# A change to a kernel

A Trainium2 kernel in raw Bass for eight cores. Each change is traced through the code before it is run; then its result is given, and at the end why.

## The inputs

From the reference program:

~~~python
kernel_name = 'mk_seq_postln_d1_jaxref_2048_64ac91'
~~~

The reference program's inputs, by name, type and shape, before any split over the cores:

~~~text
L0_attn_x: float32 [1, 8192, 2048]
L0_attn_Wq: float32 [2048, 2048]
L0_attn_Wk: float32 [2048, 2048]
L0_attn_Wv: float32 [2048, 2048]
L0_attn_Wo: float32 [2048, 2048]
L0_attn_dog_params: float32 [32, 7]
L0_attn_sinks: float32 [32]
L0_ffn_weight: float32 [2048, 2048]
L0_ffn_lora_A: float32 [8, 16, 2048]
L0_ffn_lora_B: float32 [8, 2048, 16]
L0_ffn_router_w: float32 [8, 2048]
~~~

## The kernel

This version passes the check below.

~~~python
import numpy as np
import contextlib
import collections
import concourse.bass as bass
import concourse.mybir as mybir
from concourse.bass_utils import run_bass_kernel_spmd
F32 = mybir.dt.float32
BF16 = mybir.dt.bfloat16
ALU = mybir.AluOpType
ACT = mybir.ActivationFunctionType
NCORES = 8
DM = 2048
TOWN = 1024
TALL = 1536
NPAIR = 16
NI = 16
BIG = 1.0e30
HUGE = 3.0e38
EPS = 1e-5
SCALE = 64 ** -0.5
SQ2 = float(np.sqrt(2.0))
GW = 768
ENGINE_SEM = {"T": "sT", "V": "sV", "S": "sS", "G": "sG"}
DMA_RING = {"Y": [f"dY{i}" for i in range(12)], "G": [f"dG{i}" for i in range(8)]}
ALL_SEMS = list(ENGINE_SEM.values()) + DMA_RING["Y"] + DMA_RING["G"]
class Plan:
    def __init__(self):
        self.queue = {e: [] for e in "TVSGY"}
        self.value = {s: 0 for s in ALL_SEMS}
        self.waited = {e: {} for e in "TVSGY"}
        self.turn = {"Y": 0, "G": 0}
    def put(self, eng, fn, after=(), mark=False, dma=False):
        after = [t for t in after if t is not None]
        signal = None
        if dma:
            ring = DMA_RING[eng]
            sem = ring[self.turn[eng] % len(ring)]
            self.turn[eng] += 1
            if self.value[sem]:
                after.append((sem, self.value[sem]))
            self.value[sem] += 16
            signal = (sem, 16)
        elif mark:
            sem = ENGINE_SEM[eng]
            self.value[sem] += 1
            signal = (sem, 1)
        waits = []
        for s, v in after:
            if eng == "T" and s == "sT":
                continue
            if self.waited[eng].get(s, 0) < v:
                self.waited[eng][s] = v
                waits.append((s, v))
        self.queue[eng].append((fn, waits, signal))
        return (signal[0], self.value[signal[0]]) if signal else None
    def emit(self, block, sems):
        def runner(items):
            def run(eng):
                for fn, waits, signal in items:
                    for s, v in waits:
                        eng.wait_ge(sems[s], v)
                    ins = fn(eng)
                    if signal is not None:
                        ins.then_inc(sems[signal[0]], signal[1])
            return run
        block.tensor(runner(self.queue["T"]))
        block.vector(runner(self.queue["V"]))
        block.scalar(runner(self.queue["S"]))
        block.gpsimd(runner(self.queue["G"]))
        block.sync(runner(self.queue["Y"]))
class Feed:
    def __init__(self):
        self.work = collections.deque()
        self.debt = 0.0
    def add(self, name, gen):
        self.work.append((name, gen))
    def one(self):
        try:
            self.debt -= next(self.work[0][1])
        except StopIteration:
            self.work.popleft()
    def run(self, cols):
        self.debt += cols
        while self.work and self.debt > 0:
            self.one()
        if not self.work:
            self.debt = 0.0
    def until(self, names):
        while any(name in names for name, _ in self.work):
            self.one()
    def drain(self):
        while self.work:
            self.one()
        self.debt = 0.0
def build_program(nc):
    x_in = nc.dram_tensor("xt", [3 * 128, NI * 512], F32, kind="ExternalInput")
    xr_in = nc.dram_tensor("xr", [TOWN, DM], F32, kind="ExternalInput")
    wq_in = nc.dram_tensor("wq", [NPAIR * 128, NI * 128], F32, kind="ExternalInput")
    wk_in = nc.dram_tensor("wk", [NPAIR * 128, NI * 128], F32, kind="ExternalInput")
    wv_in = nc.dram_tensor("wv", [8 * 128, NI * 256], F32, kind="ExternalInput")
    wo_in = nc.dram_tensor("wo", [4 * 128, NI * 512], F32, kind="ExternalInput")
    wt_in = nc.dram_tensor("wt", [4 * 128, NI * 512], F32, kind="ExternalInput")
    ar_in = nc.dram_tensor("ar", [128, NI * 136], F32, kind="ExternalInput")
    bt_in = nc.dram_tensor("bt", [128, DM], F32, kind="ExternalInput")
    dog_in = nc.dram_tensor("dog", [32, 8], F32, kind="ExternalInput")
    snk_in = nc.dram_tensor("snk", [128, 32], F32, kind="ExternalInput")
    cid_in = nc.dram_tensor("cid", [32, 4], F32, kind="ExternalInput")
    y_out = nc.dram_tensor("y", [TOWN, DM], F32, kind="ExternalOutput")
    g_dram = nc.dram_tensor("gscr", [2 * 32, GW], F32, kind="Internal")
    NB = 106400
    sb = nc.alloc_sbuf_tensor("sb", [128, NB], BF16)
    sf = sb.bitcast(F32)
    NF = NB // 2
    top = [0]
    def take(n):
        off = top[0]
        top[0] += (n + 15) // 16 * 16
        assert top[0] <= NB, top[0]
        return off
    XT = [take(8192) for _ in range(3)]
    AT = take(16384)
    WO0 = take(8192)
    LATE0 = top[0]
    WK, WQ = [0, 0], [0, 0]
    WK[0], WQ[0] = take(2048), take(2048)
    WK[1], WQ[1] = take(2048), take(2048)
    WV = [take(4096) for _ in range(2)]
    LATE1 = top[0]
    KT = [take(1536) for _ in range(2)]
    QT = [take(1024) for _ in range(2)]
    VS = [take(3072) for _ in range(2)]
    PB = [take(642) for _ in range(6)]
    PT = [[take(2560) for _ in range(2)] for _ in range(2)]
    BI = [[take(2 * 642) for _ in range(2)] for _ in range(2)]
    HB = [[take(2 * 512) for _ in range(2)] for _ in range(2)]
    SX = [take(2 * 642) for _ in range(4)]
    LATE2 = top[0]
    IDB = take(128)
    NSK = take(2 * 32)
    STA = [take(2 * 8) for _ in range(4)]
    LNS = [take(2 * 32) for _ in range(8)]
    DGP = SX[3]
    SETUP = PT[0][0]
    WO = [WO0] + XT
    R1 = [WV[0], WK[0], WV[1], WK[1]] + [LATE1 + 4096 * t for t in range(4)]
    WT = [LATE1 + 16384, WO0, XT[0], XT[1]]
    ART = LATE1 + 16384 + 8192
    BTT = ART + 2176
    YB = [BTT + 2048, BTT + 4096]
    SCX = [YB[1] + 2048 + 128 * k for k in range(4)]
    SCT = [SCX[3] + 128 + 128 * k for k in range(8)]
    RTS = [SCT[7] + 128 + 128 * k for k in range(2)]
    assert LATE0 + 16384 <= LATE1 and RTS[1] + 128 <= LATE2
    def b(off, *dims, row=0, rows=128):
        return bass.AP(sb, row * NB + off, [[NB, rows]] + [list(d) for d in dims])
    def f(off, *dims, row=0, rows=128):
        return bass.AP(sf, row * NF + off // 2, [[NF, rows]] + [list(d) for d in dims])
    ctx = contextlib.ExitStack()
    psP = [ctx.enter_context(nc.psum_tensor(f"psP{i}", [128, 512], F32)) for i in range(2)]
    psT = [ctx.enter_context(nc.psum_tensor(f"psT{i}", [128, 1024], BF16)) for i in range(2)]
    psS = [ctx.enter_context(nc.psum_tensor(f"psS{i}", [128, 1024], F32)) for i in range(2)]
    sems = {s: ctx.enter_context(nc.semaphore(s)) for s in ALL_SEMS}
    def p(t, off, *dims, row=0, rows=128):
        pitch = 512 if t is psP[0] or t is psP[1] else 1024
        return bass.AP(t, row * pitch + off, [[pitch, rows]] + [list(d) for d in dims])
    plan = Plan()
    put = plan.put
    def load_cast(dst, src, row0, cols, width, after=(), c0=0):
        return put("G", lambda g: g.dma_start(
            out=b(dst, [1, width]),
            in_=bass.AP(src, row0 * cols + c0, [[cols, 128], [1, width]])),
            after=after, dma=True)
    wk_tok, wq_tok, wv_tok = {}, {}, {}
    wk_done, wq_done, wv_done = {}, {}, {}
    x_tok = [[None] * 4 for _ in range(3)]
    def load_wk(pr):
        wk_tok[pr] = load_cast(WK[pr % 2], wk_in, pr * 128, NI * 128, 2048,
                               after=[wk_done.get(pr - 2)])
    def load_wq(pr):
        wq_tok[pr] = load_cast(WQ[pr % 2], wq_in, pr * 128, NI * 128, 2048,
                               after=[wq_done.get(pr - 2)])
    def load_wv(g):
        wv_tok[g] = load_cast(WV[g % 2], wv_in, g * 128, NI * 256, 4096,
                              after=[wv_done.get(g - 2)])
    def load_x(blk):
        for q in range(4):
            x_tok[blk][q] = load_cast(XT[blk] + q * 2048, x_in, blk * 128, NI * 512, 2048,
                                      c0=q * 2048)
    t_dog = put("Y", lambda y: y.dma_start(out=f(DGP, [1, 8], rows=32), in_=dog_in.ap()),
                dma=True)
    t_cid = put("Y", lambda y: y.dma_start(out=f(DGP + 16, [1, 4], rows=32), in_=cid_in.ap()),
                dma=True)
    t_snk = put("Y", lambda y: y.dma_start(out=f(NSK, [1, 32]), in_=snk_in.ap()), dma=True)
    load_wk(0)
    load_x(0)
    load_wv(0)
    load_x(1)
    load_wq(0)
    regs = {}
    def fill_zero(g):
        regs["zero"] = g.alloc_register("fillzero")
        return g.reg_mov(regs["zero"], 0.0)
    put("G", fill_zero)
    t_i0 = put("G", lambda g: g.memset(b(IDB, [1, 128]), 1.0), mark=True)
    t_id = put("G", lambda g: g.affine_select(
        b(IDB, [1, 128]), b(IDB, [1, 128]), [[-1, 128]], ALU.is_equal, regs["zero"],
        base=0, channel_multiplier=1), after=[t_i0], mark=True)
    DST, TA, TB, GG, GH = [SETUP + 2 * GW * k for k in range(5)]
    t_dst = put("G", lambda g: g.iota(f(DST, [1, GW], rows=32), [[-1, GW]], base=639,
                                      channel_multiplier=0,
                                      allow_small_or_imprecise_dtypes=True), mark=True)
    load_wk(1)
    load_x(2)
    load_wq(1)
    load_wv(1)
    def col(k, n=1, step=1):
        return f(DGP + 2 * k, [step, n], rows=32)
    def vop(fn, *after):
        return put("V", fn, after=after, mark=True)
    def sop(fn, *after):
        return put("S", fn, after=after, mark=True)
    t_neg = vop(lambda v: v.tensor_scalar_mul(f(NSK, [1, 32]), f(NSK, [1, 32]), -1.0), t_snk)
    z = col(1, 2, 3)
    mu = col(2, 2, 3)
    az, ez, dz, eq, lz, sp, ac, nb_, na1, ncc, flg = (
        col(12, 2), col(14, 2), col(16, 2), col(18, 2), col(20, 2), col(22, 2), col(24, 2),
        col(26, 2), col(28), col(29), col(30))
    t = vop(lambda v: v.tensor_scalar_mul(az, z, -1.0), t_dog)
    t = vop(lambda v: v.tensor_tensor(az, az, z, ALU.min), t)
    t = sop(lambda s: s.activation(ez, az, ACT.Exp), t)
    t = vop(lambda v: v.tensor_scalar_add(dz, ez, 1.0), t)
    tl = sop(lambda s: s.activation(lz, dz, ACT.Ln), t)
    t = vop(lambda v: v.tensor_scalar_add(dz, dz, -1.0), t, tl)
    t = vop(lambda v: v.tensor_single_scalar(eq, dz, 0.0, ALU.is_equal), t)
    t = vop(lambda v: v.tensor_tensor(dz, dz, eq, ALU.add), t)
    t = vop(lambda v: v.tensor_tensor(lz, lz, eq, ALU.add), t, tl)
    t = vop(lambda v: v.reciprocal(dz, dz), t)
    t = vop(lambda v: v.tensor_tensor(lz, lz, dz, ALU.mult), t)
    t = vop(lambda v: v.tensor_tensor(lz, lz, ez, ALU.mult), t)
    t = vop(lambda v: v.scalar_tensor_tensor(out=sp, in0=z, scalar=0.0, in1=lz,
                                             op0=ALU.max, op1=ALU.add), t)
    t = vop(lambda v: v.tensor_scalar_mul(sp, sp, SQ2), t)
    t = vop(lambda v: v.reciprocal(ac, sp), t)
    t_ab = vop(lambda v: v.scalar_tensor_tensor(out=nb_, in0=mu, scalar=-1.0, in1=ac,
                                                op0=ALU.mult, op1=ALU.mult), t)
    t_n1 = vop(lambda v: v.tensor_scalar_mul(na1, col(0), -1.0), t_dog)
    t_n2 = vop(lambda v: v.tensor_scalar_mul(ncc, col(6), -1.0), t_dog)
    t_fl = vop(lambda v: v.tensor_scalar(flg, col(8), 0.0, BIG, ALU.is_equal, ALU.mult), t_cid)
    def row(off, c0=0, n=GW):
        return f(off + 2 * c0, [1, n], rows=32)
    t1 = sop(lambda s: s.activation(row(TA), row(DST), ACT.Square, bias=col(26),
                                    scale=col(24)), t_dst, t_ab)
    t1 = sop(lambda s: s.activation(row(TA), row(TA), ACT.Exp, scale=-1.0), t1)
    t2 = sop(lambda s: s.activation(row(TB), row(DST), ACT.Square, bias=col(27),
                                    scale=col(25)), t_dst, t_ab)
    t2 = sop(lambda s: s.activation(row(TB), row(TB), ACT.Exp, scale=-1.0), t2)
    t = vop(lambda v: v.tensor_scalar(row(GG), row(TA), na1, ncc, ALU.mult, ALU.add),
            t1, t_n1, t_n2)
    t = vop(lambda v: v.scalar_tensor_tensor(out=row(GG), in0=row(TB), scalar=col(3),
                                             in1=row(GG), op0=ALU.mult, op1=ALU.add), t, t2)
    t = vop(lambda v: v.memset(row(GG, 0, 128), BIG), t)
    t = vop(lambda v: v.memset(row(GG, 640, GW - 640), BIG), t)
    t_gh = vop(lambda v: v.tensor_scalar(row(GH), row(GG), flg, None, ALU.add), t, t_fl)
    t_g = [put("Y", lambda y, k=k: y.dma_start(
        out=bass.AP(g_dram, k * 32 * GW, [[GW, 32], [1, GW]]), in_=row([GG, GH][k])),
        after=[t_gh], dma=True) for k in range(2)]
    t_pz = [vop(lambda v, k=k: v.memset(p(psS[k], 640, [1, 1]), 0.0)) for k in range(2)]
    bias_tok, halo_tok = {}, {}
    ttr_last, ttr_halo_last, sink_tok = {}, {}, {}
    def load_bias(pr):
        for hh in range(2):
            h = 2 * pr + hh
            sink_tok[pr, hh] = put("S", lambda s, h=h, pr=pr, hh=hh: s.activation(
                f(BI[pr % 2][hh] + 2 * 640, [1, 1]), f(NSK + 2 * h, [1, 1]), ACT.Copy),
                after=[t_neg, ttr_last.get(pr - 2)], mark=True)
            bias_tok[pr, hh] = put("Y", lambda y, h=h, pr=pr, hh=hh: y.dma_start(
                out=f(BI[pr % 2][hh], [1, 640]),
                in_=bass.AP(g_dram, h * GW, [[1, 128], [1, 640]])),
                after=[t_g[0], ttr_last.get(pr - 2)], dma=True)
            halo_tok[pr, hh] = put("Y", lambda y, h=h, pr=pr, hh=hh: y.dma_start(
                out=f(HB[pr % 2][hh], [1, 512]),
                in_=bass.AP(g_dram, (32 + h) * GW, [[1, 128], [1, 512]])),
                after=[t_g[1], ttr_halo_last.get(pr - 2)], dma=True)
    load_bias(0)
    banks = list(psP)
    bank_free = dict.fromkeys(range(2))
    bank_ready = collections.deque(range(2))
    def next_bank():
        k = bank_ready.popleft()
        return k, banks[k]
    def release(k, tok):
        bank_free[k] = tok
        bank_ready.append(k)
        return tok
    def bank_ap(bank, *dims, rows=128):
        tens, off = bank if isinstance(bank, tuple) else (bank, 0)
        return p(tens, off, *dims, rows=rows)
    k_tok, q_tok, v_tok = {}, {}, {}
    s_last, pv_last = {}, {}
    def k_group(pr, blk):
        k, bank = next_bank()
        for i in range(NI):
            tok = put("T", lambda t, i=i: t.matmul(
                bank_ap(bank, [1, 512]), b(WK[pr % 2] + i * 128, [1, 128]),
                b(XT[blk] + i * 512, [1, 512]), start=(i == 0), stop=(i == NI - 1)),
                after=[wk_tok[pr], x_tok[blk][i // 4], bank_free[k]], mark=(i == NI - 1))
            yield 512
        wk_done[pr] = tok
        k_tok[pr, blk] = release(k, put("S", lambda s: s.activation(
            b(KT[pr % 2] + blk * 512, [1, 512]), bank_ap(bank, [1, 512]), ACT.Copy),
            after=[tok, s_last.get(pr - 2)], mark=True))
    def q_group(pr, blk):
        k, bank = next_bank()
        for i in range(NI):
            tok = put("T", lambda t, i=i: t.matmul(
                bank_ap(bank, [1, 512]), b(WQ[pr % 2] + i * 128, [1, 128]),
                b(XT[blk + 1] + i * 512, [1, 512]), start=(i == 0), stop=(i == NI - 1)),
                after=[wq_tok[pr], x_tok[blk + 1][i // 4], bank_free[k]],
                mark=(i == NI - 1))
            yield 512
        wq_done[pr] = tok
        q_tok[pr, blk] = release(k, put("S", lambda s: s.activation(
            b(QT[pr % 2] + blk * 512 + 127, [128, 4], [-1, 128]),
            bank_ap(bank, [128, 4], [1, 128]), ACT.Copy,
            scale=-SCALE), after=[tok, s_last.get(pr - 2)], mark=True))
    def v_group(g, tile):
        k, bank = next_bank()
        blk, part = tile // 4, tile % 4
        for i in range(NI):
            tok = put("T", lambda t, i=i: t.matmul(
                bank_ap(bank, [1, 256]), b(XT[blk] + i * 512 + part * 128, [1, 128]),
                b(WV[g % 2] + i * 256, [1, 256]), start=(i == 0), stop=(i == NI - 1)),
                after=[wv_tok[g], x_tok[blk][i // 4], bank_free[k]], mark=(i == NI - 1))
            yield 256
        wv_done[g] = tok
        v_tok[g, tile] = release(k, put("S", lambda s: s.activation(
            b(VS[g % 2] + tile * 256, [1, 256]), bank_ap(bank, [1, 256]), ACT.Copy),
            after=[tok, pv_last.get(2 * g - 3)], mark=True))
    steps = [(pr, n, c) for pr in range(NPAIR) for n in range(2) for c in range(4)]
    s_tok, e_tok, norm_tok, tr_tok = {}, {}, {}, {}
    at_tok = {}
    def scores(u):
        pr, n, c = steps[u]
        tile = n * 4 + c
        for part in range(2):
            for hh in range(2):
                c0, w = ((0, 512), (512, 128))[part]
                s_tok[u, hh] = put("T", lambda t, hh=hh, c0=c0, w=w: t.matmul(
                    p(psS[hh], c0, [1, w]),
                    b(QT[pr % 2] + tile * 128, [1, 128], row=64 * hh, rows=64),
                    b(KT[pr % 2] + tile * 128 + c0, [1, w], row=64 * hh, rows=64),
                    start=True, stop=True, tile_position=(64 * hh, 0)),
                    after=[k_tok[pr, n], k_tok[pr, n + 1], q_tok[pr, n], t_pz[hh],
                           ttr_tok.get((u - 1, hh))], mark=(part == 1))
        s_last[pr] = s_tok[u, 1]
    def bias_min(u, hh):
        pr, n, c = steps[u]
        st = STA[u % 4]
        sx = SX[u % 2 * 2 + hh]
        halo = (4 - c) * 128 if n == 0 else 0
        first = None
        if halo:
            first = put("V", lambda v: v.tensor_tensor_reduce(
                out=f(sx, [1, halo]), in0=p(psS[hh], 0, [1, halo]),
                in1=f(HB[pr % 2][hh], [1, halo]), scale=1.0, scalar=HUGE,
                op0=ALU.add, op1=ALU.min, accum_out=f(st + 4 * hh, [1, 1])),
                after=[s_tok[u, hh], halo_tok[pr, hh], e_tok.get((u - 2, hh))], mark=True)
            ttr_halo_last[pr] = first
        init = f(st + 4 * hh, [1, 1]) if halo else HUGE
        ttr_last[pr] = ttr_tok[u, hh] = put("V", lambda v: v.tensor_tensor_reduce(
            out=f(sx + 2 * halo, [1, 641 - halo]), in0=p(psS[hh], halo, [1, 641 - halo]),
            in1=f(BI[pr % 2][hh] + 2 * halo, [1, 641 - halo]), scale=1.0, scalar=init,
            op0=ALU.add, op1=ALU.min, accum_out=f(st + 4 * hh + 2, [1, 1])),
            after=[s_tok[u, hh], bias_tok[pr, hh], sink_tok[pr, hh], first,
                   e_tok.get((u - 2, hh))], mark=True)
    ttr_tok = {}
    def exponent(u, hh):
        st = STA[u % 4]
        e_tok[u, hh] = put("S", lambda s: s.activation(
            b(PB[u % 3 * 2 + hh], [1, 641]), f(SX[u % 2 * 2 + hh], [1, 641]), ACT.Exp,
            bias=f(st + 4 * hh + 2, [1, 1]), scale=-1.0,
            accum_out=f(st + 8 + 2 * hh, [1, 1])),
            after=[ttr_tok[u, hh], tr_tok.get((u - 3, hh))], mark=True)
    def normalise(u):
        st = STA[u % 4]
        rec = put("V", lambda v: v.reciprocal(f(st + 12, [1, 2]), f(st + 8, [1, 2])),
                  after=[e_tok[u, 0], e_tok[u, 1]], mark=True)
        for hh in range(2):
            pb = PB[u % 3 * 2 + hh]
            norm_tok[u, hh] = put("V", lambda v, hh=hh, pb=pb: v.tensor_scalar_mul(
                b(pb, [1, 640]), b(pb, [1, 640]), f(st + 12 + 2 * hh, [1, 1])),
                after=[rec, e_tok[u, hh]], mark=True)
    def transpose(u, hh):
        for k in range(5):
            tr_tok[u, hh] = put("T", lambda t, k=k: t.transpose(
                p(psT[hh], k * 128, [1, 128]), b(PB[u % 3 * 2 + hh] + k * 128, [1, 128]),
                b(IDB, [1, 128])), after=[norm_tok[u, hh], psT_free[hh], t_id],
                mark=(k == 4))
    psT_free = [None, None]
    pt_tok = {}
    def unload(u, hh):
        pr, n, c = steps[u]
        dst = b(PT[n][hh] + c * 640, [1, 640])
        src = p(psT[hh], 0, [1, 640])
        after = [tr_tok[u, hh], pv_last.get((pr - 1, n))]
        if hh == 0:
            tok = put("V", lambda v: v.tensor_copy(dst, src), after=after, mark=True)
        else:
            tok = put("S", lambda s: s.activation(dst, src, ACT.Copy), after=after, mark=True)
        pt_tok[u, hh] = psT_free[hh] = tok
    def pv(pr, n):
        g = pr // 2
        u = pr * 8 + n * 4
        k, bank = next_bank()
        ready = [pt_tok[u + c, hh] for c in range(4) for hh in range(2)]
        for kb in (3, 4, 2, 5, 1, 6, 0, 7):
            c0, c1 = max(0, kb - 4), min(3, kb)
            for hh in range(2):
                tok = put("T", lambda t, hh=hh, kb=kb, c0=c0, c1=c1: t.matmul(
                    p(bank, c0 * 128, [1, (c1 - c0 + 1) * 128], row=64 * hh, rows=64),
                    b(VS[g % 2] + (n * 4 + kb) * 256 + ((2 * pr + hh) % 4) * 64, [1, 64]),
                    b(PT[n][hh] + c0 * 640 + (kb - c0) * 128, [512, c1 - c0 + 1], [1, 128]),
                    start=(kb == 3), stop=(kb == 7), tile_position=(0, 64 * hh)),
                    after=ready + [v_tok[g, n * 4 + kb], bank_free[k]], mark=(kb == 7))
        pv_last[pr, n] = tok
        if n == 1:
            pv_last[pr] = tok
        at_tok[pr, n] = release(k, put("V", lambda v: v.tensor_copy(
            b(AT + pr * 1024 + n * 512, [1, 512]), p(bank, 0, [1, 512])),
            after=[tok], mark=True))
    wo_tok, wt_tok = {}, {}
    wo_done = {}
    r_tok = {}
    ln_tok = {}
    stat_tok = {}
    def wo_mm(t, oc, i, k, bank, first, last):
        return put("T", lambda e: e.matmul(
            bank_ap(bank, [1, 512]), b(AT + i * 1024 + t * 128, [1, 128]),
            b(WO[oc] + i * 512, [1, 512]), start=first, stop=last),
            after=[wo_tok[oc], at_tok[i, t // 4], bank_free[k]], mark=last)
    def wo_group(t, oc, i0=0, i1=NI):
        k, bank = next_bank()
        for i in range(i0, i1):
            tok = wo_mm(t, oc, i, k, bank, i == i0, i == i1 - 1)
            yield 512
        wo_done[oc] = tok
        add_chunk(t, oc, k, bank, tok, 0, i1 == NI)
        if i1 == NI:
            left[t] -= 1
            if not left[t]:
                norm1(t)
    left = [4] * 8
    def add_chunk(t, oc, k, bank, tok, which, whole=True):
        rc = R1[t] + oc * 1024
        r = release(k, put("V", lambda v: v.tensor_tensor(
            f(rc, [1, 512]), bank_ap(bank, [1, 512]), f(rc, [1, 512]), ALU.add),
            after=[tok, r_tok[t]], mark=True))
        if not whole:
            r_tok[t] = r
            return
        stat_tok[t] = put("V", lambda v: v.bn_stats(
            f(LNS[t] + 12 * oc, [1, 6]), f(rc, [1, 512])), after=[r], mark=True)
    def ln_scales(t, which):
        ls = LNS[t]
        a = put("V", lambda v: v.bn_aggr(f(ls + 48, [1, 2]), f(ls, [1, 24])),
                after=[stat_tok[t]], mark=True)
        e = put("V", lambda v: v.tensor_scalar_add(f(ls + 52, [1, 1]), f(ls + 50, [1, 1]), EPS),
                after=[a], mark=True)
        l = put("S", lambda s: s.activation(f(ls + 54, [1, 1]), f(ls + 52, [1, 1]), ACT.Ln),
                after=[e], mark=True)
        return put("S", lambda s: s.activation(f(ls + 56, [1, 1]), f(ls + 54, [1, 1]), ACT.Exp,
                                               scale=-0.5), after=[l], mark=True)
    yb_tok, yb_free = {}, {0: None, 1: None}
    def norm1(t):
        ls = LNS[t]
        rs = ln_scales(t, 0)
        ln_tok[t] = r_tok[t] = put("V", lambda v: v.tensor_scalar(
            f(R1[t], [1, DM]), f(R1[t], [1, DM]), f(ls + 48, [1, 1]), f(ls + 56, [1, 1]),
            ALU.subtract, ALU.mult), after=[rs, stat_tok[t]], mark=True)
        if t in (4, 5):
            y_cast(t)
    def y_cast(t):
        yb_tok[t] = put("S", lambda s: s.activation(b(YB[t % 2], [1, DM]), f(R1[t], [1, DM]),
                                                    ACT.Copy),
                        after=[ln_tok[t], yb_free[t % 2], late_tok[0]], mark=True)
    yt_tok = {}
    def y_transpose(t, half):
        for k in range(8):
            tok = put("T", lambda e, k=k: e.transpose(
                p(psT[half], k * 128, [1, 128]), b(YB[t % 2] + (half * 8 + k) * 128, [1, 128]),
                b(IDB, [1, 128])), after=[yb_tok[t], psT_free[half], t_id], mark=(k == 7))
        yb_free[t % 2] = tok
        yt_tok[t] = psT_free[half] = put("S", lambda s: s.activation(
            b(AT + half * 8 * 1024 + t * 128, [1024, 8], [1, 128]),
            p(psT[half], 0, [128, 8], [1, 128]), ACT.Copy), after=[tok], mark=True)
        if half == 1 and t + 2 in ln_tok:
            y_cast(t + 2)
    scx_tok, scx_free = {}, dict.fromkeys(range(4))
    sct_tok = {}
    rt_tok = {}
    def router(t):
        k, bank = next_bank()
        for i in range(NI):
            tok = put("T", lambda e, i=i: e.matmul(
                bank_ap(bank, [1, 136]), b(AT + i * 1024 + t * 128, [1, 128]),
                b(ART + i * 136, [1, 136]), start=(i == 0), stop=(i == NI - 1)),
                after=[art_tok[0], yt_tok[t], bank_free[k]], mark=(i == NI - 1))
        rs = RTS[t % 2]
        tens, off = bank if isinstance(bank, tuple) else (bank, 0)
        lg, mx, rep, mr, ex, wd = (f(rs + 16 * j, [1, 8]) for j in range(6))
        nm, dn = f(rs + 96, [1, 1]), f(rs + 98, [1, 1])
        w1 = vop(lambda v: v.tensor_copy(lg, p(tens, off, [1, 8])), tok, scx_tok.get(t - 2))
        w2 = vop(lambda v: v.max(out=mx, in_=lg), w1)
        w3 = vop(lambda v: v.tensor_copy(f(rs + 32, [1, 2]), f(rs + 16, [1, 2])), w2, t_rep[t % 2])
        w4 = vop(lambda v: v.tensor_scalar_mul(nm, f(rs + 16, [1, 1]), -1.0), w2)
        w5 = vop(lambda v: v.match_replace(out=mr, in_to_replace=rep, in_values=lg,
                                           imm_value=-HUGE), w3)
        e1 = sop(lambda s: s.activation(ex, lg, ACT.Exp, bias=nm), w4)
        w6 = vop(lambda v: v.tensor_single_scalar(mr, mr, -HUGE, ALU.is_equal), w5)
        w7 = vop(lambda v: v.tensor_tensor_reduce(
            out=wd, in0=mr, in1=ex, scale=1.0, scalar=0.0, op0=ALU.mult, op1=ALU.add,
            accum_out=dn), w6, e1)
        w8 = vop(lambda v: v.reciprocal(dn, dn), w7)
        w9 = vop(lambda v: v.tensor_scalar(wd, wd, dn, 2.0, ALU.mult, ALU.mult), w8)
        scx_tok[t] = release(k, vop(lambda v: v.tensor_tensor(
            b(SCX[t % 4], [16, 8], [1, 16]), p(tens, off + 8, [16, 8], [1, 16]),
            f(rs + 80, [1, 8], [0, 16]), ALU.mult), w9, scx_free[t % 4]))
    def scx_transpose(t):
        tok = put("T", lambda e: e.transpose(
            p(psT[t % 2], 0, [1, 128]), b(SCX[t % 4], [1, 128]), b(IDB, [1, 128])),
            after=[scx_tok[t], psT_free[t % 2], t_id], mark=True)
        scx_free[t % 4] = tok
        sct_tok[t] = psT_free[t % 2] = put("S", lambda s: s.activation(
            b(SCT[t], [1, 128]), p(psT[t % 2], 0, [1, 128]), ACT.Copy), after=[tok], mark=True)
    def ffn_main(t, oc):
        k, bank = next_bank()
        for i in range(NI):
            put("T", lambda e, i=i: e.matmul(
                bank_ap(bank, [1, 512]), b(AT + i * 1024 + t * 128, [1, 128]),
                b(WT[oc] + i * 512, [1, 512]), start=(i == 0), stop=False),
                after=[wt_tok[oc], yt_tok[t], bank_free[k]])
        return k, bank
    def ffn_low(t, oc, k, bank):
        tok = put("T", lambda e: e.matmul(
            bank_ap(bank, [1, 512]), b(SCT[t], [1, 128]), b(BTT + oc * 512, [1, 512]),
            start=False, stop=True), after=[sct_tok[t], btt_tok[0]], mark=True)
        add_chunk(t, oc, k, bank, tok, 1)
        if oc == 3:
            norm2(t)
    out_tok = []
    def norm2(t):
        ls = LNS[t]
        rs = ln_scales(t, 1)
        for half in range(2):
            tok = put("V", lambda v, half=half: v.tensor_scalar(
                f(R1[t] + half * 2048, [1, 1024]), f(R1[t] + half * 2048, [1, 1024]),
                f(ls + 48, [1, 1]), f(ls + 56, [1, 1]), ALU.subtract, ALU.mult),
                after=[rs, stat_tok[t]], mark=True)
            out_tok.append(put("Y", lambda y, half=half: y.dma_start(
                out=bass.AP(y_out, t * 128 * DM + half * 1024, [[DM, 128], [1, 1024]]),
                in_=f(R1[t] + half * 2048, [1, 1024])), after=[tok], dma=True))
    feed = Feed()
    def k_or_q(kind, pr, blk):
        feed.add((kind, pr, blk), (k_group if kind == "k" else q_group)(pr, blk))
    def v_tiles(g, tiles):
        for tl in tiles:
            feed.add(("v", g, tl), v_group(g, tl))
    late_tok = [None]
    art_tok, btt_tok = [None], [None]
    t_rep = [None, None]
    def load_r(t, eng, after):
        r_tok[t] = put(eng, lambda e: e.dma_start(
            out=f(R1[t], [1, DM]),
            in_=bass.AP(xr_in, t * 128 * DM, [[DM, 128], [1, DM]])), after=after, dma=True)
    def load_wo(oc, after=()):
        wo_tok[oc] = load_cast(WO[oc], wo_in, oc * 128, NI * 512, 8192, after=after)
    k_or_q("k", 0, 0)
    v_tiles(0, range(4))
    k_or_q("k", 0, 1)
    k_or_q("q", 0, 0)
    feed.drain()
    def window_work(pr):
        if pr == 0:
            v_tiles(0, range(4, 8))
            k_or_q("k", 1, 0)
            k_or_q("k", 1, 1)
        k_or_q("k", pr, 2)
        k_or_q("q", pr, 1)
        if pr % 2 == 0:
            v_tiles(pr // 2, range(8, 12) if pr == 0 else range(6, 12))
        if pr + 1 < NPAIR:
            if pr:
                k_or_q("k", pr + 1, 0)
                k_or_q("k", pr + 1, 1)
            k_or_q("q", pr + 1, 0)
        if pr % 2 == 1 and pr // 2 + 1 < 8:
            v_tiles(pr // 2 + 1, range(6))
        if pr == 15:
            for t, oc in EARLY:
                feed.add(("w", t, oc), wo_group(t, oc, 0, NI - 1))
    EARLY = [(0, 0), (1, 0), (2, 0), (0, 1)]
    LATER = [(3, 0), (1, 1), (2, 1), (3, 1)]
    pending_pv = collections.deque()
    def pv_due(u):
        if pending_pv and u >= pending_pv[0][0]:
            _, pr, n = pending_pv.popleft()
            feed.until([("v", pr // 2, tl) for tl in range(4 * n, 4 * n + 8)])
            pv(pr, n)
            if pr == 15 and n == 0:
                for (t, oc), (t2, oc2) in zip(LATER, EARLY):
                    feed.add(("w", t, oc), wo_group(t, oc))
                    feed.add(("w", t2, oc2), wo_group(t2, oc2, NI - 1, NI))
                for oc in (2, 3):
                    for t in range(4):
                        feed.add(("w", t, oc), wo_group(t, oc))
    U = len(steps) - 1
    for u, (pr, n, c) in enumerate(steps):
        if n == 0 and c == 0:
            feed.until([("k", pr, 0), ("k", pr, 1), ("q", pr, 0)])
            window_work(pr)
            quota = (73728 if pr == 0 else 65536) / 8
        if n == 1 and c == 0:
            feed.until([("k", pr, 2), ("q", pr, 1)])
            if pr + 2 < NPAIR:
                load_wk(pr + 2)
                load_wq(pr + 2)
            if pr == 14:
                load_r(1, "G", [wk_done[14], wq_done[14]])
            if pr == 15:
                load_r(3, "G", [wk_done[15], wq_done[15]])
                load_wo(3, [wk_done[15], wq_done[15], wv_done[7]])
        scores(u)
        bias_min(u, 0)
        bias_min(u, 1)
        feed.run(quota * 0.25)
        exponent(u, 0)
        if u > 1:
            transpose(u - 2, 0)
            transpose(u - 2, 1)
            unload(u - 2, 0)
        feed.run(quota * 0.25)
        if u > 1:
            unload(u - 2, 1)
        exponent(u, 1)
        if u:
            normalise(u - 1)
        if c == 3:
            pending_pv.append((u + 3, pr, n))
        pv_due(u)
        feed.run(quota * 0.5)
        if n == 0 and c == 0 and pr + 1 < NPAIR:
            load_bias(pr + 1)
        if n == 1 and c == 3:
            if pr % 2 == 0 and pr // 2 + 2 < 8:
                load_wv(pr // 2 + 2)
            if pr == 2:
                load_wo(0)
            if pr == 12:
                load_r(0, "G", [wv_done[6]])
            if pr == 14:
                feed.until([("k", 15, 0), ("k", 15, 1), ("q", 15, 0)])
                load_wo(1, [wk_done[15], wv_done[7]])
                load_r(2, "G", [wv_done[7]])
                load_wo(2, [wq_done[15], wv_done[7]])
    normalise(U)
    for u in (U - 1, U):
        for hh in range(2):
            transpose(u, hh)
            unload(u, hh)
        feed.run(4096 if u < U else 8192)
    pv_due(U + 3)
    late = [pv_last[15], at_tok[15, 1], e_tok[U, 0], e_tok[U, 1]]
    for t in range(4, 8):
        load_r(t, "Y", late)
    wt_tok[0] = load_cast(WT[0], wt_in, 0, NI * 512, 8192, after=late)
    art_tok[0] = load_cast(ART, ar_in, 0, NI * 136, NI * 136, after=late)
    btt_tok[0] = load_cast(BTT, bt_in, 0, DM, DM, after=late)
    late_tok[0] = at_tok[15, 1]
    for k in range(2):
        t_rep[k] = vop(lambda v, k=k: v.memset(f(RTS[k] + 32, [1, 8]), HUGE), *late)
    for i in range(4):
        banks.append((psS[i // 2], 512 * (i % 2)))
        release(2 + i, ttr_tok[U, i // 2])
    feed.drain()
    y_cast(0)
    y_cast(1)
    idx = 0
    for oc in range(4):
        for t in range(4, 8):
            for w in wo_group(t, oc):
                pass
            idx += 1
            if 3 <= idx < 11:
                y_transpose((idx - 3) // 2, (idx - 3) % 2)
        if oc < 3:
            wt_tok[oc + 1] = load_cast(WT[oc + 1], wt_in, (oc + 1) * 128, NI * 512, 8192,
                                       after=[wo_done[oc]])
    for t in range(4):
        router(t)
    held = []
    for t in range(4):
        held.append((t, 0) + ffn_main(t, 0))
        scx_transpose(t)
    for h in held:
        ffn_low(*h)
    idx = 0
    for oc in range(1, 4):
        for t in range(4):
            ffn_low(t, oc, *ffn_main(t, oc))
            idx += 1
            if idx <= 8:
                y_transpose(4 + (idx - 1) // 2, (idx - 1) % 2)
            if idx in (8, 9, 10, 11):
                router(4 + idx - 8)
            if idx in (9, 10, 11, 12):
                scx_transpose(4 + idx - 9)
    for t in range(4, 8):
        for oc in range(4):
            ffn_low(t, oc, *ffn_main(t, oc))
    def finish_all(y):
        ins = None
        for s in DMA_RING["Y"]:
            if plan.value[s]:
                ins = y.wait_ge(sems[s], plan.value[s])
        return ins
    put("Y", finish_all, after=out_tok)
    with nc.Block() as block:
        plan.emit(block, sems)
    ctx.close()
    return nc
def kernel(L0_attn_x, L0_attn_Wq, L0_attn_Wk, L0_attn_Wv, L0_attn_Wo,
           L0_attn_dog_params, L0_attn_sinks, L0_ffn_weight, L0_ffn_lora_A,
           L0_ffn_lora_B, L0_ffn_router_w):
    f32 = np.float32
    x = np.asarray(L0_attn_x, dtype=f32).reshape(8192, DM)
    def cols(w, width):
        w = np.asarray(w, dtype=f32)
        n = w.shape[1] // width
        return np.ascontiguousarray(
            w.reshape(NI, 128, n, width).transpose(2, 1, 0, 3).reshape(n * 128, NI * width))
    wq = cols(L0_attn_Wq, 128)
    wk = cols(L0_attn_Wk, 128)
    wv = cols(L0_attn_Wv, 256)
    wo = cols(L0_attn_Wo, 512)
    wt = cols(np.asarray(L0_ffn_weight, dtype=f32).T, 512)
    at = np.asarray(L0_ffn_lora_A, dtype=f32).reshape(128, DM).T
    rw = np.asarray(L0_ffn_router_w, dtype=f32).T
    ar = cols(np.concatenate([rw, at], axis=1), 136)
    bt = np.ascontiguousarray(
        np.transpose(np.asarray(L0_ffn_lora_B, dtype=f32), (0, 2, 1)).reshape(128, DM))
    dog = np.zeros((32, 8), f32)
    dog[:, :7] = np.asarray(L0_attn_dog_params, dtype=f32)
    snk = np.ascontiguousarray(np.broadcast_to(
        np.asarray(L0_attn_sinks, dtype=f32).reshape(1, 32), (128, 32)))
    nc = bass.Bass("TRN2", target_bir_lowering=False)
    build_program(nc)
    mybir.codegen_inst_isa_subclasses(nc)
    def flip(a):
        return np.ascontiguousarray(a.reshape(-1, 128, DM)[:, ::-1]).reshape(-1, DM)
    in_maps = []
    for c in range(NCORES):
        own = x[c * TOWN:(c + 1) * TOWN]
        halo = x[c * TOWN - 512:c * TOWN] if c else np.zeros((512, DM), f32)
        xs = np.concatenate([halo, own], axis=0)
        xt = xs.reshape(3, 512, NI, 128).transpose(0, 3, 2, 1).reshape(3 * 128, NI * 512)
        in_maps.append({
            "xt": np.ascontiguousarray(xt), "xr": flip(own),
            "wq": wq, "wk": wk, "wv": wv, "wo": wo, "wt": wt, "ar": ar, "bt": bt,
            "dog": dog, "snk": snk, "cid": np.full((32, 4), float(c), f32),
        })
    res = run_bass_kernel_spmd(nc, in_maps, core_ids=list(range(NCORES)))
    y = np.concatenate([flip(r["y"]) for r in res.results], axis=0)
    return y.reshape(1, 8192, DM)
~~~

## The check

Each version is built for the chip and then run in the instruction-level simulator with its race detector on. The run must end, and the outputs must be finite and agree with the reference within bounds. A version can fail by a data race, a semaphore race, a deadlock, NaN or inf, wrong values, a read of memory that it has not written, or a refusal by the build. The simulator fills memory that was never written with NaN and refuses most reads of bytes that still belong to an earlier tile.

## Change 1, to the kernel above

~~~diff
--- before.py
+++ after.py
@@ -156,12 +156,13 @@
     def f(off, *dims, row=0, rows=128):
         return bass.AP(sf, row * NF + off // 2, [[NF, rows]] + [list(d) for d in dims])
     ctx = contextlib.ExitStack()
-    psP = [ctx.enter_context(nc.psum_tensor(f"psP{i}", [128, 512], F32)) for i in range(2)]
+    psP = [ctx.enter_context(nc.psum_tensor(f"psP{i}", [128, 512], F32)) for i in range(3)]
     psT = [ctx.enter_context(nc.psum_tensor(f"psT{i}", [128, 1024], BF16)) for i in range(2)]
-    psS = [ctx.enter_context(nc.psum_tensor(f"psS{i}", [128, 1024], F32)) for i in range(2)]
+    psS = ctx.enter_context(nc.psum_tensor("psS", [128, 1536], F32))
+    HEAD = (0, 768)
     sems = {s: ctx.enter_context(nc.semaphore(s)) for s in ALL_SEMS}
     def p(t, off, *dims, row=0, rows=128):
-        pitch = 512 if t is psP[0] or t is psP[1] else 1024
+        pitch = 1536 if t is psS else 1024 if t is psT[0] or t is psT[1] else 512
         return bass.AP(t, row * pitch + off, [[pitch, rows]] + [list(d) for d in dims])
     plan = Plan()
     put = plan.put
@@ -264,7 +265,7 @@
     t_g = [put("Y", lambda y, k=k: y.dma_start(
         out=bass.AP(g_dram, k * 32 * GW, [[GW, 32], [1, GW]]), in_=row([GG, GH][k])),
         after=[t_gh], dma=True) for k in range(2)]
-    t_pz = [vop(lambda v, k=k: v.memset(p(psS[k], 640, [1, 1]), 0.0)) for k in range(2)]
+    t_pz = [vop(lambda v, k=k: v.memset(p(psS, HEAD[k] + 640, [1, 1]), 0.0)) for k in range(2)]
     bias_tok, halo_tok = {}, {}
     ttr_last, ttr_halo_last, sink_tok = {}, {}, {}
     def load_bias(pr):
@@ -283,8 +284,8 @@
                 after=[t_g[1], ttr_halo_last.get(pr - 2)], dma=True)
     load_bias(0)
     banks = list(psP)
-    bank_free = dict.fromkeys(range(2))
-    bank_ready = collections.deque(range(2))
+    bank_free = dict.fromkeys(range(3))
+    bank_ready = collections.deque(range(3))
     def next_bank():
         k = bank_ready.popleft()
         return k, banks[k]
@@ -342,17 +343,17 @@
     def scores(u):
         pr, n, c = steps[u]
         tile = n * 4 + c
-        for part in range(2):
-            for hh in range(2):
-                c0, w = ((0, 512), (512, 128))[part]
-                s_tok[u, hh] = put("T", lambda t, hh=hh, c0=c0, w=w: t.matmul(
-                    p(psS[hh], c0, [1, w]),
-                    b(QT[pr % 2] + tile * 128, [1, 128], row=64 * hh, rows=64),
-                    b(KT[pr % 2] + tile * 128 + c0, [1, w], row=64 * hh, rows=64),
-                    start=True, stop=True, tile_position=(64 * hh, 0)),
-                    after=[k_tok[pr, n], k_tok[pr, n + 1], q_tok[pr, n], t_pz[hh],
-                           ttr_tok.get((u - 1, hh))], mark=(part == 1))
-        s_last[pr] = s_tok[u, 1]
+        for hh, c0, w, last in ((0, 0, 512, False), (1, 0, 256, False),
+                                (1, 256, 384, False), (0, 512, 128, True)):
+            tok = put("T", lambda t, hh=hh, c0=c0, w=w: t.matmul(
+                p(psS, HEAD[hh] + c0, [1, w]),
+                b(QT[pr % 2] + tile * 128, [1, 128], row=64 * hh, rows=64),
+                b(KT[pr % 2] + tile * 128 + c0, [1, w], row=64 * hh, rows=64),
+                start=True, stop=True, tile_position=(64 * hh, 0)),
+                after=[k_tok[pr, n], k_tok[pr, n + 1], q_tok[pr, n], t_pz[0], t_pz[1],
+                       ttr_tok.get((u - 1, 0)), ttr_tok.get((u - 1, 1))], mark=last)
+        s_tok[u] = tok
+        s_last[pr] = tok
     def bias_min(u, hh):
         pr, n, c = steps[u]
         st = STA[u % 4]
@@ -361,17 +362,17 @@
         first = None
         if halo:
             first = put("V", lambda v: v.tensor_tensor_reduce(
-                out=f(sx, [1, halo]), in0=p(psS[hh], 0, [1, halo]),
+                out=f(sx, [1, halo]), in0=p(psS, HEAD[hh], [1, halo]),
                 in1=f(HB[pr % 2][hh], [1, halo]), scale=1.0, scalar=HUGE,
                 op0=ALU.add, op1=ALU.min, accum_out=f(st + 4 * hh, [1, 1])),
-                after=[s_tok[u, hh], halo_tok[pr, hh], e_tok.get((u - 2, hh))], mark=True)
+                after=[s_tok[u], halo_tok[pr, hh], e_tok.get((u - 2, hh))], mark=True)
             ttr_halo_last[pr] = first
         init = f(st + 4 * hh, [1, 1]) if halo else HUGE
         ttr_last[pr] = ttr_tok[u, hh] = put("V", lambda v: v.tensor_tensor_reduce(
-            out=f(sx + 2 * halo, [1, 641 - halo]), in0=p(psS[hh], halo, [1, 641 - halo]),
+            out=f(sx + 2 * halo, [1, 641 - halo]), in0=p(psS, HEAD[hh] + halo, [1, 641 - halo]),
             in1=f(BI[pr % 2][hh] + 2 * halo, [1, 641 - halo]), scale=1.0, scalar=init,
             op0=ALU.add, op1=ALU.min, accum_out=f(st + 4 * hh + 2, [1, 1])),
-            after=[s_tok[u, hh], bias_tok[pr, hh], sink_tok[pr, hh], first,
+            after=[s_tok[u], bias_tok[pr, hh], sink_tok[pr, hh], first,
                    e_tok.get((u - 2, hh))], mark=True)
     ttr_tok = {}
     def exponent(u, hh):
@@ -586,14 +587,16 @@
             k_or_q("k", 1, 1)
         k_or_q("k", pr, 2)
         k_or_q("q", pr, 1)
-        if pr % 2 == 0:
-            v_tiles(pr // 2, range(8, 12) if pr == 0 else range(6, 12))
+        if pr and pr % 2 == 0:
+            v_tiles(pr // 2, range(6, 8))
         if pr + 1 < NPAIR:
             if pr:
                 k_or_q("k", pr + 1, 0)
                 k_or_q("k", pr + 1, 1)
             k_or_q("q", pr + 1, 0)
-        if pr % 2 == 1 and pr // 2 + 1 < 8:
+        if pr % 2 == 0:
+            v_tiles(pr // 2, range(8, 12))
+        elif pr // 2 + 1 < 8:
             v_tiles(pr // 2 + 1, range(6))
         if pr == 15:
             for t, oc in EARLY:
@@ -678,9 +681,9 @@
     late_tok[0] = at_tok[15, 1]
     for k in range(2):
         t_rep[k] = vop(lambda v, k=k: v.memset(f(RTS[k] + 32, [1, 8]), HUGE), *late)
-    for i in range(4):
-        banks.append((psS[i // 2], 512 * (i % 2)))
-        release(2 + i, ttr_tok[U, i // 2])
+    for i in range(3):
+        banks.append((psS, 512 * i))
+        release(3 + i, ttr_tok[U, 1])
     feed.drain()
     y_cast(0)
     y_cast(1)
@@ -700,6 +703,7 @@
     held = []
     for t in range(4):
         held.append((t, 0) + ffn_main(t, 0))
+    for t in range(4):
         scx_transpose(t)
     for h in held:
         ffn_low(*h)
@@ -712,11 +716,13 @@
                 y_transpose(4 + (idx - 1) // 2, (idx - 1) % 2)
             if idx in (8, 9, 10, 11):
                 router(4 + idx - 8)
-            if idx in (9, 10, 11, 12):
-                scx_transpose(4 + idx - 9)
+            if idx in (11, 12):
+                scx_transpose(4 + idx - 11)
     for t in range(4, 8):
         for oc in range(4):
             ffn_low(t, oc, *ffn_main(t, oc))
+            if t == 4 and oc < 2:
+                scx_transpose(6 + oc)
     def finish_all(y):
         ins = None
         for s in DMA_RING["Y"]:
~~~

### Trace

1. Hunks in order.
 - PSUM: `psP` goes from two to three banks. `psS` becomes one [128,1536] F32 tensor, with heads at columns 0 and 768. The pitch in `p` follows.
 - `t_pz` memsets columns 640 and 1408.
 - `bank_free` and `bank_ready` cover 3.
 - `scores` issues four matmuls under one token `s_tok[u]`, with waits on both heads' `ttr_tok`.
 - `bias_min` reads at `HEAD[hh]`.
 - `window_work` moves v tiles 8..11 of an even pair behind `q(pr+1,0)`. Tiles 6 and 7 stay early.
 - The late banks are three slices of `psS`, numbered 3..5.
 - `scx_transpose` 0..3 come after all four held `ffn_main`. Transposes 4 and 5 sit at idx 11 and 12, and 6 and 7 follow ffn (4,0) and (4,1).

2. PSUM space is 3*2 KiB + 2*2 KiB + 6 KiB = 16 KiB, which is exactly eight banks. The old sum was 2+2+4 banks. It fits.

3. Bank crossing in `scores`:
 - (0,0,512) covers 0..511, bank 0.
 - (1,0,256) covers 768..1023, bank 1.
 - (1,256,384) covers 1024..1407, bank 2.
 - (0,512,128) covers 512..639, bank 1.
 No output crosses a bank. Each matmul is its own start/stop group, and the Trainium skill's PSUM page says `first_mm` clears bits and not data. Head 1's values in bank 1 therefore survive the last matmul, and columns 640 and 1408 are never matmul outputs in `scores`, so the zeros stay through the score steps.

4. Can two row tiles meet in bank 1? Head 1 runs at `tile_position=(64,0)` and head 0 at (0,0), and both write bank 1. That PSUM page warns that simultaneous writes from different row tiles collide. Between them stands (1,256,384), on the same row tile as the first writer. It has to stream after (1,0,256), and matmuls start and complete in order, so the last one starts after the first has streamed. The margin is the drain only. No semaphore orders the pair, so this stays a residual risk.

5. Do the readers see all four writes? Only the last matmul is marked, and matmuls complete in program order, so `s_tok[u]` covers the others. `s_last[pr] = tok` covers the QT and KT reads. VectorE reads both heads after that token, and `scores(u+1)` waits on `ttr_tok` of both heads, so PE and VectorE do not share bank 1 at one time. The two old-style keys `s_tok[u, hh]` were read only in `bias_min`, and both are renamed.

6. Bank rotation: `pv` calls `p(bank, ...)` with a bare tensor. Tuples are appended only after `pv_due(U + 3)`, so it always sees a psP. `banks.append` gives indices 3, 4, 5, matching `release(3 + i, ...)`. `ttr_tok[U,1]` is the later VectorE token and covers head 0. Four held banks out of six leave two free.

7. Tail transposes: `ffn_low(4,0)` needs `sct_tok[4]`, set at idx 11. `ffn_low(6,0)` needs `sct_tok[6]`, set after (4,0). `router(4)` at idx 8 finds `scx_free[0]` set. Every wait names an instruction put earlier, so no cycle can form.

8. Feed order: does a weight buffer get reloaded too early? `load_wv(pr // 2 + 2)` runs at n=1, c=3 of an even pair, with `after=[wv_done.get(g - 2)]`. The value is whatever `wv_done` holds when that Python line runs, and `v_group` sets `wv_done[g] = tok` only after its last yield has been resumed.

9. Pair 0 by hand. The queue is now v(0,4..7) 4*16*256 = 16384; k(1,0), k(1,1) 16384; k(0,2), q(0,1) 16384; q(1,0) 8192; v(0,8..11) 16384. The sum is 73728. `quota = 73728 / 8` = 9216 per step, run as 2304 + 2304 + 4608. The opening `feed.drain()` left debt 0.
 - After four steps the budget is 36864. `feed.until([("k",0,2), ("q",0,1)])` then forces emission to 49152, so debt is -12288.
 - The until in `pv_due` at u=6 names tiles 0..7, all gone.
 - After the last run of u=7 the budget is 73728, so debt reaches 0 exactly when 73728 columns are emitted.
 The work queue never empties earlier, so debt is not reset.

10. What is the state at that point? `while self.work and self.debt > 0` stops at debt 0, just after the yield of matmul i=15 of v(0,11). All 16 matmuls of tile 11 are on the PE queue, but its generator has not been resumed. `wv_done[0]` is still tile 10's token. In the old order the unfinished last item was q(1,0), and tile 11 had been closed long before.

11. Then `load_wv(2)` puts a DMA into WV[0], waiting on tile 10's last matmul. Tile 11's sixteen matmuls read `b(WV[g % 2] + i * 256, [1, 256])`, WV[0], after that token. Does any other wait cover them? `put` adds only the ring's previous DMA value. `load_wk(2)` and `load_wq(2)`, earlier on the GpSimd queue, waited for `wk_done[0]` and `wq_done[0]`, which precede tile 11. `waited` removes waits and adds none. Nothing orders the 4096-column write against those reads.

12. Repetition: pair 2 queues k(2,2), q(2,1) 16384; v 6,7 8192; k(3,0), k(3,1), q(3,0) 24576; v 8..11 16384. That sums to 65536 against a quota total of 65536, and pair 1 also sums to 65536. The same one-tile gap returns at each even pair, and at pr=12 `load_r(0, "G", [wv_done[6]])` has it too. Deferred tiles still precede their `pv`, through `feed.until` at step 2 of the next pair.

13. Weighing: the certain fault is the WV[0] reload, ordered only after tile 10 while tile 11 still reads the buffer. It exists on every schedule from the end of pair 0. The row-tile sharing of bank 1 is only possible, and would be the same class. If the DMA lands early the values may suffer as well, but the unordered accesses should be reported first. The forecast is a data race.

Verdict before the run: it fails with a data race (chance of passing: 6 in 100).

### Result

The version failed with a data race.

~~~text
PsumBankConflict: PSUM bank conflict (core 0): PE WRITE(psS) and the earlier PE WRITE(psS) both use PSUM bank 6, partitions 0-31, and nothing orders them: the earlier instruction is PE instruction #114 and engine PE is only synchronized with PE instructions through #112. PSUM collision: two Tensor Engine matmuls from different row tiles (stationary operands at SBUF partitions 64 and 0, tiling mode 64x128) write the same PSUM bank quadrant (partitions 0-127 and 0-127) without ordering. The PE array runs different row tiles of one tiling mode concurrently; on trn2 this is NRT error 1004 (PSUM_COLLISION) at 4 or more fp32 columns per matmul and silently wrong sums at 1-2 columns.
Prior Instruction I-178 :  PE Matmult out=[dt.float32@psS_set+768:[[1536, 128], [1, 256]]] in=[dt.bfloat16@sb_set+6875136:[[106400, 64], [1, 256]], dt.bfloat16@sb_set+6878208:[[106400, 64], [1, 128]]] start_tensor_calc=True stop_tensor_calc=True tile_size=(64, 128) tile_position=(64, 0) 
Current Instruction I-180 :  PE Matmult out=[dt.float32@psS_set+512:[[1536, 128], [1, 128]]] in=[dt.bfloat16@sb_set+66048:[[106400, 64], [1, 128]], dt.bfloat16@sb_set+68608:[[106400, 64], [1, 128]]] start_tensor_calc=True stop_tensor_calc=True tile_size=(64, 128) tile_position=(0, 0)  update:S[sT]++1
~~~

## Trying a fix

Step 4 described this collision as a residual risk. I-178 is the (1, 0, 256) matmul at `psS` column 768, row tile 64, PE instruction #114. I-180 is (0, 512, 128) at column 512, row tile 0. Both use bank 6, and PE is synchronized only through #112. The repair needs a PE wait. Steps 10 to 12 found the stale `wv_done`, mended too.

~~~diff
--- before.py
+++ after.py
@@ -47,6 +47,4 @@
         waits = []
         for s, v in after:
-            if eng == "T" and s == "sT":
-                continue
             if self.waited[eng].get(s, 0) < v:
                 self.waited[eng][s] = v
@@ -344,4 +342,5 @@
         pr, n, c = steps[u]
         tile = n * 4 + c
+        fence = None
         for hh, c0, w, last in ((0, 0, 512, False), (1, 0, 256, False),
                                 (1, 256, 384, False), (0, 512, 128, True)):
@@ -352,5 +351,7 @@
                 start=True, stop=True, tile_position=(64 * hh, 0)),
                 after=[k_tok[pr, n], k_tok[pr, n + 1], q_tok[pr, n], t_pz[0], t_pz[1],
-                       ttr_tok.get((u - 1, 0)), ttr_tok.get((u - 1, 1))], mark=last)
+                       ttr_tok.get((u - 1, 0)), ttr_tok.get((u - 1, 1)),
+                       fence if last else None], mark=last or (hh, c0) == (1, 0))
+            fence = fence or tok
         s_tok[u] = tok
         s_last[pr] = tok
@@ -655,4 +656,6 @@
             load_bias(pr + 1)
         if n == 1 and c == 3:
+            if pr % 2 == 0:
+                feed.until([("v", pr // 2, 11)])
             if pr % 2 == 0 and pr // 2 + 2 < 8:
                 load_wv(pr // 2 + 2)
~~~

The last score matmul now waits for the completion of the first writer of bank 6, and `put` no longer drops that wait. No other tensor-queue entry passes an `sT` token, so no other wait appears. Closing tile 11 before the reloads makes `wv_done` final for `load_wv`, `load_r(0)` and the pair 14 loads. The new wait names an earlier matmul, so it cannot deadlock. The remaining risk is a hidden fault in the six-bank tail. Chance of passing: 87 in 100.

The patched version passed the check.

The run confirms the patched version under the check; it was not run on a chip. The completion wait cures the bank conflict. What it gives up is the freedom to start the last score matmul before the first writer of the shared bank has completed. The `feed.until` hunk also closes tile 11 before the pair 14 loads, but no run tested it alone, so it is not proven.

## Why change 1 failed

The deciding rule is on the Trainium skill's PSUM page: different row tiles may not access one bank at the same time, and software must synchronise them. Queue order does not count. Before the change the heads lay in separate tensors, `psS[0]` and `psS[1]`, and shared no bank.

Chip harm is unclear: a 384-column matmul stands between the two, and whether the writes would overlap on a chip was not run.

The trace in hindsight. The outcome was forecast rightly, by another cause. Step 4 found the reported pair and noted that "No semaphore orders the pair", but left it as a residual risk.

Step 13 is false in "the unordered accesses should be reported first", said of the WV[0] reload: the bank conflict was reported. It is also false in "is only possible", because the missing order is fixed in the code for each `scores` call.

Step 5 is false in "were read only in `bias_min`": the old `scores` also read a key, in `s_last[pr] = s_tok[u, 1]`. The slip is harmless, since the change replaces that line with `s_last[pr] = tok`.

The WV[0] finding in steps 8 to 12 recounts correctly, but the failing run neither confirms nor refutes it. The patched version lacks that fault, since tile 11 is closed before the reload reads `wv_done`.

To carry over. When PSUM tensors are packed so that matmuls of one tiling mode at different `tile_position` rows write the same bank and quadrant, look for a semaphore wait or an explicit drain that orders those writes, and check whether the wait helper discards the engine's own semaphore. A matmul in between on the same queue is not that wait.
